# Rework of the kernel's tail: how the two scatter accumulators are added into the result across VectorE and GpSimd, and the order of the final loads and stores

A Trainium2 kernel in raw Bass, reviewed for correctness before it was run.

## The reference

~~~python
import numpy as np
import jax
import jax.numpy as jnp
def _softmax(x, axis=-1):
    return jax.nn.softmax(x, axis=axis)
def _gelu(x):
    return jax.nn.gelu(x, approximate=True)
def _silu(x):
    return jax.nn.silu(x)
def _sigmoid(x):
    return jax.nn.sigmoid(x)
def _layernorm(x, axis=-1, eps=1e-05):
    m = jnp.mean(x, axis=axis, keepdims=True)
    v = jnp.var(x, axis=axis, keepdims=True)
    return (x - m) / jnp.sqrt(v + eps)
def _scatter_add(tgt, idx, src, axis=0):
    return tgt.at[idx].add(src)
def _segment_sum(src, seg, n):
    return jax.ops.segment_sum(src, seg, n)
kernel_name = 'mk_prb_d1_jaxref_r8_c2b5ee'
def setup_inputs(seed: int=0):
    np.random.seed(seed)
    _w = jnp.asarray
    def _L0_attn_setup():
        import jax, jax.numpy as jnp
        import numpy as np
        D_MODEL = 128
        NUM_HEADS = 16
        DEPTH = D_MODEL // NUM_HEADS
        EPS_LN = 0.001
        EPS_QK = 1e-06
        def _split_heads(t):
            B, L, _ = t.shape
            return t.reshape(B, L, NUM_HEADS, DEPTH).transpose(0, 2, 1, 3)
        def _forward(x, Wq, bq, Wk, bk, Wv, bv, Wq2, bq2, Wk2, bk2, Wv2, bv2, Wo, bo, gamma, beta):
            B, L, _ = x.shape
            q = x @ Wq + bq
            k = x @ Wk + bk
            v = x @ Wv + bv
            q = _split_heads(q @ Wq2 + bq2)
            k = _split_heads(k @ Wk2 + bk2)
            v = _split_heads(v @ Wv2 + bv2)
            q = jax.nn.elu(q) + 1.0
            k = jax.nn.elu(k) + 1.0
            S = jnp.einsum('bhld,bhle->bhde', k, q)
            out = jnp.einsum('bhmd,bhde->bhme', v, S)
            qks = jnp.einsum('bhld,bhld->bhl', q, k) + EPS_QK
            out = out / qks[..., None]
            out = out.transpose(0, 2, 1, 3).reshape(B, L, D_MODEL)
            out = out @ Wo + bo
            y = x + out
            mu = jnp.mean(y, axis=-1, keepdims=True)
            var = jnp.var(y, axis=-1, keepdims=True)
            return gamma * (y - mu) * jax.lax.rsqrt(var + EPS_LN) + beta
        key = jax.random.key(seed)
        ks = jax.random.split(key, 16)
        s = 1.0 / np.sqrt(D_MODEL)
        def W(k):
            return jax.random.normal(k, (D_MODEL, D_MODEL), jnp.float32) * s
        def b(k):
            return jnp.zeros((D_MODEL,), jnp.float32)
        return {'x': jax.random.normal(ks[0], (4, 512, D_MODEL), jnp.float32), 'Wq': W(ks[1]), 'bq': b(ks[1]), 'Wk': W(ks[2]), 'bk': b(ks[2]), 'Wv': W(ks[3]), 'bv': b(ks[3]), 'Wq2': W(ks[4]), 'bq2': b(ks[4]), 'Wk2': W(ks[5]), 'bk2': b(ks[5]), 'Wv2': W(ks[6]), 'bv2': b(ks[6]), 'Wo': W(ks[7]), 'bo': b(ks[7]), 'gamma': jnp.ones((D_MODEL,), jnp.float32), 'beta': jnp.zeros((D_MODEL,), jnp.float32)}
    _L0_attn_in = _L0_attn_setup()
    def _L0_ffn_setup():
        import jax, jax.numpy as jnp
        import numpy as np
        TOPK = 8
        NUM_EXPERTS = 64
        FFN = 384
        CAPACITY = 160
        def _swiglu(x, w1, w2):
            h = x @ w1.T
            x1, x2 = jnp.split(h, 2, axis=-1)
            return x1 * jax.nn.silu(x2) @ w2.T
        key = jax.random.key(seed)
        ks = jax.random.split(key, 6)
        B, S, H = (1, 64, 128)
        scale = 0.02
        return {'hidden_states': jax.random.normal(ks[0], (B, S, H), jnp.float32), 'wg': jax.random.normal(ks[1], (NUM_EXPERTS, H), jnp.float32) * scale, 'shared_w1': jax.random.normal(ks[2], (2 * FFN, H), jnp.float32) * scale, 'shared_w2': jax.random.normal(ks[3], (H, FFN), jnp.float32) * scale, 'expert_w1': jax.random.normal(ks[4], (NUM_EXPERTS, 2 * FFN, H), jnp.float32) * scale, 'expert_w2': jax.random.normal(ks[5], (NUM_EXPERTS, H, FFN), jnp.float32) * scale}
    _L0_ffn_in = _L0_ffn_setup()
    _d = {'L0_attn_x': _L0_attn_in['x'], 'L0_attn_Wq': _L0_attn_in['Wq'], 'L0_attn_bq': _L0_attn_in['bq'], 'L0_attn_Wk': _L0_attn_in['Wk'], 'L0_attn_bk': _L0_attn_in['bk'], 'L0_attn_Wv': _L0_attn_in['Wv'], 'L0_attn_bv': _L0_attn_in['bv'], 'L0_attn_Wq2': _L0_attn_in['Wq2'], 'L0_attn_bq2': _L0_attn_in['bq2'], 'L0_attn_Wk2': _L0_attn_in['Wk2'], 'L0_attn_bk2': _L0_attn_in['bk2'], 'L0_attn_Wv2': _L0_attn_in['Wv2'], 'L0_attn_bv2': _L0_attn_in['bv2'], 'L0_attn_Wo': _L0_attn_in['Wo'], 'L0_attn_bo': _L0_attn_in['bo'], 'L0_attn_gamma': _L0_attn_in['gamma'], 'L0_attn_beta': _L0_attn_in['beta'], 'L0_ffn_wg': _L0_ffn_in['wg'], 'L0_ffn_shared_w1': _L0_ffn_in['shared_w1'], 'L0_ffn_shared_w2': _L0_ffn_in['shared_w2'], 'L0_ffn_expert_w1': _L0_ffn_in['expert_w1'], 'L0_ffn_expert_w2': _L0_ffn_in['expert_w2']}
    _x0 = _d['L0_attn_x']
    _d['L0_attn_x'] = jax.random.normal(jax.random.fold_in(jax.random.key(seed), 1), (16, 256, 128), dtype=_x0.dtype)
    del _x0
    return _d
def reference(L0_attn_x, L0_attn_Wq, L0_attn_bq, L0_attn_Wk, L0_attn_bk, L0_attn_Wv, L0_attn_bv, L0_attn_Wq2, L0_attn_bq2, L0_attn_Wk2, L0_attn_bk2, L0_attn_Wv2, L0_attn_bv2, L0_attn_Wo, L0_attn_bo, L0_attn_gamma, L0_attn_beta, L0_ffn_wg, L0_ffn_shared_w1, L0_ffn_shared_w2, L0_ffn_expert_w1, L0_ffn_expert_w2):
    def _L0_attn_ref(x, Wq, bq, Wk, bk, Wv, bv, Wq2, bq2, Wk2, bk2, Wv2, bv2, Wo, bo, gamma, beta):
        import jax, jax.numpy as jnp
        import numpy as np
        D_MODEL = 128
        NUM_HEADS = 16
        DEPTH = D_MODEL // NUM_HEADS
        EPS_LN = 0.001
        EPS_QK = 1e-06
        def _split_heads(t):
            B, L, _ = t.shape
            return t.reshape(B, L, NUM_HEADS, DEPTH).transpose(0, 2, 1, 3)
        def _forward(x, Wq, bq, Wk, bk, Wv, bv, Wq2, bq2, Wk2, bk2, Wv2, bv2, Wo, bo, gamma, beta):
            B, L, _ = x.shape
            q = x @ Wq + bq
            k = x @ Wk + bk
            v = x @ Wv + bv
            q = _split_heads(q @ Wq2 + bq2)
            k = _split_heads(k @ Wk2 + bk2)
            v = _split_heads(v @ Wv2 + bv2)
            q = jax.nn.elu(q) + 1.0
            k = jax.nn.elu(k) + 1.0
            S = jnp.einsum('bhld,bhle->bhde', k, q)
            out = jnp.einsum('bhmd,bhde->bhme', v, S)
            qks = jnp.einsum('bhld,bhld->bhl', q, k) + EPS_QK
            out = out / qks[..., None]
            out = out.transpose(0, 2, 1, 3).reshape(B, L, D_MODEL)
            out = out @ Wo + bo
            y = x + out
            mu = jnp.mean(y, axis=-1, keepdims=True)
            var = jnp.var(y, axis=-1, keepdims=True)
            return gamma * (y - mu) * jax.lax.rsqrt(var + EPS_LN) + beta
        return _forward(x, Wq, bq, Wk, bk, Wv, bv, Wq2, bq2, Wk2, bk2, Wv2, bv2, Wo, bo, gamma, beta)
    def _L0_ffn_ref(hidden_states, wg, shared_w1, shared_w2, expert_w1, expert_w2):
        import jax, jax.numpy as jnp
        import numpy as np
        TOPK = 8
        NUM_EXPERTS = 64
        FFN = 384
        CAPACITY = 160
        def _swiglu(x, w1, w2):
            h = x @ w1.T
            x1, x2 = jnp.split(h, 2, axis=-1)
            return x1 * jax.nn.silu(x2) @ w2.T
        B, S, H = hidden_states.shape
        T = B * S
        x = hidden_states.reshape(T, H)
        shared_out = _swiglu(x, shared_w1, shared_w2)
        logits = x.astype(jnp.float32) @ wg.T
        gates = jax.nn.softmax(logits, axis=-1)
        w_topk, idx_topk = jax.lax.top_k(gates, TOPK)
        denom = jnp.maximum(w_topk.sum(-1, keepdims=True), jnp.finfo(jnp.float32).eps)
        w_topk = w_topk / denom
        A = T * TOPK
        flat_e = idx_topk.reshape(A)
        flat_w = w_topk.reshape(A)
        flat_t = jnp.repeat(jnp.arange(T), TOPK)
        order = jnp.argsort(flat_e)
        se, st, sw = (flat_e[order], flat_t[order], flat_w[order])
        counts = jnp.zeros(NUM_EXPERTS, jnp.int32).at[flat_e].add(1)
        starts = jnp.cumsum(counts) - counts
        rank = jnp.arange(A) - starts[se]
        valid = rank < CAPACITY
        buf = jnp.zeros((NUM_EXPERTS, CAPACITY, H), x.dtype).at[se, rank].set(x[st], mode='drop')
        h = jnp.einsum('ech,efh->ecf', buf, expert_w1)
        x1, x2 = jnp.split(h, 2, axis=-1)
        out = jnp.einsum('ecf,ehf->ech', x1 * jax.nn.silu(x2), expert_w2)
        y = out[se, jnp.clip(rank, 0, CAPACITY - 1)]
        y = jnp.where(valid[:, None], y * sw[:, None].astype(y.dtype), 0.0)
        combined = jnp.zeros((T, H), x.dtype).at[st].add(y)
        return (shared_out + combined).reshape(B, S, H)
    x = L0_attn_x
    xn = _layernorm(x, axis=-1)
    x = x + _L0_attn_ref(xn, L0_attn_Wq, L0_attn_bq, L0_attn_Wk, L0_attn_bk, L0_attn_Wv, L0_attn_bv, L0_attn_Wq2, L0_attn_bq2, L0_attn_Wk2, L0_attn_bk2, L0_attn_Wv2, L0_attn_bv2, L0_attn_Wo, L0_attn_bo, L0_attn_gamma, L0_attn_beta) + _L0_ffn_ref(xn, L0_ffn_wg, L0_ffn_shared_w1, L0_ffn_shared_w2, L0_ffn_expert_w1, L0_ffn_expert_w2)
    return x
_drawn_inputs = setup_inputs
def setup_inputs(seed=0):
    import zlib
    import numpy as np
    out = dict(_drawn_inputs(seed))
    spreads = {'L0_attn_bq': (0.0, 0.8),
     'L0_attn_bk': (0.0, 0.752),
     'L0_attn_bv': (0.0, 0.57),
     'L0_attn_bq2': (0.0, 0.8),
     'L0_attn_bk2': (0.0, 0.8),
     'L0_attn_bv2': (0.0, 0.421),
     'L0_attn_bo': (0.0, 2.0),
     'L0_attn_gamma': (1.0, 0.2),
     'L0_attn_beta': (0.0, 0.655)}
    factors = {'L0_ffn_wg': 8.0,
     'L0_ffn_shared_w1': 8.0,
     'L0_ffn_shared_w2': 8.0,
     'L0_ffn_expert_w1': 8.0,
     'L0_ffn_expert_w2': 8.0}
    for name, (base, spread) in spreads.items():
        noise = np.random.default_rng([zlib.crc32(name.encode()), seed]).standard_normal(out[name].shape)
        drawn = base * np.exp(spread * noise) if base else spread * noise
        out[name] = jnp.asarray(drawn.astype(out[name].dtype))
    for name, factor in factors.items():
        out[name] = (out[name] * factor).astype(out[name].dtype)
    return out
~~~

## The kernel before

This version passed the check below.

Parts that the change does not touch are left out, as marked.

~~~python
import concourse.bass as bass
from concourse import mybir
from contextlib import ExitStack
def at_least(engine, semaphore, count):
    if count > 0:
        engine.wait_ge(semaphore, count)
def block_kernel(nc, x, weights_d, vectors_d, shared_w, expert_w, const_d, out):
    fp32, fp16, bf16, i32 = mybir.dt.float32, mybir.dt.float16, mybir.dt.bfloat16, mybir.dt.int32
    ALU, ACT, AX = mybir.AluOpType, mybir.ActivationFunctionType, mybir.AxisListType
    P = 128
    B, L, D = x.shape
    T = B * L
    NT = T // P
    TB = L // P
    E = expert_w.shape[0]
    M = 4
    NG = E // M
    CAP, TOPK = 160, 8
    REST = CAP - P
    FC = expert_w.shape[2] // P // 3
    ROW = D + E
    H, DH = 16, D // 16
    EPS_LN, EPS_ATT, EPS_QK = 1e-5, 1e-3, 1e-6
    LOW = -3.0e38
    BEHIND = 21
    RB = 4
    NR = NT // RB
    HALF = NT // 2
    WARM = 18
    ROUTED, EARLY, LATE = 4, 8, 10
    assert NG == B and M * NT == P and P + REST == CAP
    unit = {g: EARLY + g for g in range(NG - 3)}
    unit[NG - 1] = EARLY + NG - 3
    assert EARLY + len(unit) + LATE == NT
    pieces = [(0, 8), (8, 16), (16, 24), (24, 28), (28, 32)]
    gated = pieces[:3] + [(24, 32)]
# ... lines 37 to 40 left out
    ups += [('s', unit[NG - 1])]
    ups += [('s', s) for s in range(NT - LATE, NT)]
    up_at = {u: n for n, u in enumerate(ups)}
    downs = [('s', s) for s in range(ROUTED)] + [('fold',), ('fold bias',)] + [('s', s) for s in range(ROUTED, EARLY)]
    for g in range(NG):
        downs += [('e', g - 1, 3)] * (g > 0)
        downs += [('e', g, 0), ('e', g, 1), ('e', g, 2)]
        downs += [('e', g, 3)] * (g == NG - 1) + [('s', unit.get(g))] * (g in unit)
    downs += [('s', s) for s in range(NT - LATE, NT)]
    down_at = {u: n for n, u in enumerate(downs)}
    x_uses = [('rows', r) for r in range(NR)] + [('table', 0), ('table', 1), ('first', 0), ('second', 0)]
    a_uses = [('counts', r) for r in range(NR)] + [('table', 0), ('table', 1)]
    q_uses = [('logits', r) for r in range(NR)]
    v_uses = [('first counts',)]
    for g in range(NG):
        x_uses += [('pair', g)] + [('table', 2)] * (g == 0) + [('table', g + 3)] * (g + 3 < NG) + [('first', g + 1)] * (g + 1 < NG)
        a_uses += [('rest', g - 1), ('sum', g - 1)] * (g > 0) + [('table', 2)] * (g == 0) + [('same', g)] + [('table', g + 3)] * (g + 3 < NG)
        q_uses += [('qk', g)] * (g > 0) + [('out', g), ('project', g)]
        v_uses += [('values', g), ('kq', g), ('out T', g)]
    a_uses += [('rest', NG - 1), ('sum', NG - 1)]
    x_at, a_at, q_at, v_at = ({u: n for n, u in enumerate(uses)} for uses in (x_uses, a_uses, q_uses, v_uses))
    scatters = [(0, 0), (0, 1), (0, 2)]
    for g in range(1, NG):
        scatters += [(g - 1, 3), (g, 0), (g - 1, M), (g, 1), (g, 2)]
    scatters += [(NG - 1, 3), (NG - 1, M)]
    adds_to = {u: max(n, 1) % 2 for n, u in enumerate(scatters)}
    def of_pool(t):
        return t >= 2 * RB and t % RB == RB - 1
    def normalised(end):
        pools = sum(of_pool(t) for t in range(end))
        return end - pools, pools
    QUAD = 4
    ctx = ExitStack()
    with ctx:
        def sb(name, shape, dt=fp32):
            return ctx.enter_context(nc.sbuf_tensor(name, shape, dt))
        def sem(name):
            return ctx.enter_context(nc.semaphore(name))
        def dram(name, shape, dt=fp32):
            return nc.dram_tensor(name, shape, dt, kind="Internal").ap()
        xng = dram("xng", [T + P, ROW])
        cum_d = dram("cum_d", [E, NT, P], fp16)
        acc = [dram(f"acc{k}", [T + P, D]) for k in range(2)]
        cpack = sb("cpack", [P, const_d.shape[1]])
        k = 0
        def const(width):
            nonlocal k
            k += width
            return cpack[:, k - width:k]
        ident, upper_f, before_f = const(P), const(P), const(P)
# ... lines 91 to 111 left out
        shw = sb("shw", [P, 9 * P])
        x_sb = sb("x_sb", [P, NT, D])
        xn = sb("xn", [P, NT, D])
        xT = sb("xT", [P, NT * P])
# ... lines 116 to 131 left out
        thr, cnt = (sb(n, [P, M + 1]) for n in ("thr", "cnt"))
        unused = sb("unused", [P, NR + 2])
        le = sb("le", [P, M + 1, P], fp16)
        nar = sb("nar", [P, P + 2 * (M + 1)])
# ... lines 136 to 143 left out
        with ExitStack() as routing:
            diag = routing.enter_context(nc.sbuf_tensor("diag", [P, NT * (P + 1)], bf16))
            step = routing.enter_context(nc.sbuf_tensor("step", [P, NT, M, NT], bf16))
# ... lines 147 to 159 left out
        bank = [ctx.enter_context(nc.psum_tensor(f"bank{i}", [P, 512], fp32)) for i in range(8)]
        Y, X, A, AQ, AV = bank[3:8]
        s_const, s_w, s_vec, s_shw = sem("const_in"), sem("weights_in"), sem("vectors_in"), sem("shared_in")
        s_ident, s_wg = sem("ident_in"), sem("gate_weights_in")
        x_in = [sem(f"x_in{r}") for r in range(NR)]
        x_first = sem("x_in_first_half")
        acc_set, pad_set, xn_out = [sem(f"acc_set{i}") for i in range(2)], sem("pad_set"), [sem(f"xn_out{r}") for r in range(NR)]
        gw_out = sem("gates_out")
        cum_out = [sem(f"cum_out{r}") for r in range(NR)]
        cumB_in, cumB_clear = [sem(f"counts_in{k}") for k in range(3)], sem("counts_cleared")
        w_in = [[sem(f"expert_up{p}_{m}") for m in range(M)] for p in range(2)]
        wd_in = [[sem(f"expert_down{p}_{m}") for m in range(M)] for p in range(2)]
        g_in = [[sem(f"gathered{p}_{m}") for m in range(M + 1)] for p in range(2)]
        s_sc = [sem(f"scattered{m}") for m in range(M + 1)]
        acc_in = [[sem(f"acc_in{k}_{h}") for h in range(M)] for k in range(2)]
        out_sem = sem("out_done")
        half_set, zeros_set, betas_set, ones_set, cast_done, step_set, diag_set = (sem(n) for n in
            ("half_set", "zeros_set", "betas_set", "ones_set", "cast_done", "step_set", "diag_zeroed"))
# ... lines 178 to 180 left out
        top_ready, left_ready, mask_ready = sem("top_ready"), sem("left_ready"), sem("mask_ready")
        topm_ready, lgm_ready, etop_ready, ex_ready, tsum_ready, wt_ready, gw_ready = (sem(n) for n in
            ("topm_ready", "logits_less_max", "exp_top_ready", "exp_ready", "tsum_ready", "wt_ready", "gw_ready"))
        diag_ready, bounds_done, within_full, cum0_done, qk0_full, qk0_done = (sem(n) for n in
            ("diag_ready", "bounds_done", "first_within_full", "cum0_done", "first_qk_full", "first_qk_done"))
        jb_done, hot_step, table_step, cnt_step, idx_ready = (sem(n) for n in
            ("jb_done", "hot_step", "table_step", "positions_counted", "idx_ready"))
        small_done, v_ready = sem("small_copied"), sem("rest_tokens")
        x_full, x_done, a_full, a_done, q_full, q_done, v_full, v_done, y_full, y_done = (sem(n) for n in
            ("x_full", "x_done", "a_full", "a_done", "q_full", "q_done", "v_full", "v_done", "y_full", "y_done"))
        h2_full, h1_full, si_done, ac_done = sem("h2_full"), sem("h1_full"), sem("silu_done"), sem("act_done")
        xr_done, wr_step, wrest_done = sem("rest_rows_copied"), sem("wrest_step"), sem("wrest_done")
        vrep_ready, dup_step, idxr_ready = sem("vrep_ready"), sem("dup_step"), sem("idx_rest_ready")
        eu_ready, f_ready, qk_ready, qks_step, rq_ready = (sem(n) for n in
            ("eu_ready", "f_ready", "qk_product", "qks_step", "rq_ready"))
        y_stat, y_aggr, var2_ready, rstd2_ready, yg_ready, res_done = (sem(n) for n in
            ("y_stat", "y_aggr", "var2_ready", "rstd2_ready", "yg_ready", "res_done"))
        std2_ready, last_ready = sem("std2_ready"), sem("last_rstd2_ready")
        sum_done, both_done, fin_done = sem("first_added"), sem("accumulators_added"), sem("fin_done")
        block = ctx.enter_context(nc.Block())
        xr = x.rearrange("b (j p) d -> p (b j) d", p=P)
        xng_x = xng[0:T, 0:D].rearrange("(p n) d -> p n d", n=NT)
        xng_g = xng[0:T, D:ROW].rearrange("(p n) d -> p n d", n=NT)
        acc_n = [a[0:T, :].rearrange("(p n) d -> p n d", n=NT) for a in acc]
        out_n = out[0:T, :].rearrange("(n p) d -> p n d", p=P)
        def tiles(r):
            return slice(RB * r, RB * r + RB)
        def wait_normalised(engine, end):
            by_act, by_pool = normalised(end)
            engine.wait_ge(xn_ready, by_act)
            at_least(engine, xp_ready, by_pool)
        def h_view(n, which, width):
            return bank[(2 * n + 2 - which) % 3][:, 0:FC * width].rearrange("p (c n) -> p c n", c=FC)
        N_ACC = -(-((T + P) * D // P) // 1024)
        NA = NT // M
        def acc_back(k, r):
            h = RB * r // NA
            return ew[k][h][:, 0:NA * D].rearrange("p (n d) -> p n d", d=D)[:, RB * r - NA * h:RB * r - NA * h + RB, :]
        @block.sync
        def _(sp):
            def x_block(r):
                first = RB // 2 if r == 0 else 0
                sp.dma_start(x_sb[:, RB * r + first:RB * r + RB, :], xr[:, RB * r + first:RB * r + RB, :]).then_inc(x_in[r], 16)
            def up_weights(g, m):
                sp.dma_start(ew[g % 2][m][:, 0:6 * P], expert_w[M * g + m, :, 0:6 * P]).then_inc(w_in[g % 2][m], 16)
            def down_weights(g, m):
                sp.dma_start(ew[g % 2][m][:, 6 * P:], expert_w[M * g + m, :, 6 * P:]).then_inc(wd_in[g % 2][m], 16)
            sp.dma_start(x_sb[:, 0:RB // 2, :], xr[:, 0:RB // 2, :]).then_inc(x_first, 16)
            x_block(0)
            sp.dma_start(cpack[:, 0:P], const_d[:, 0:P]).then_inc(s_ident, 16)
# ... lines 231 to 245 left out
            def fill(i, k):
                flat = acc[i].rearrange("(p r) d -> p (r d)", p=P)
                n = min(1024, flat.shape[1] - k)
                sp.dma_start(flat[:, k:k + n], (betas, zeros)[i][:, 0:n]).then_inc(acc_set[i], 16)
            def counts_in(q):
# ... lines 251 to 255 left out
            def cum_store(r):
                sp.wait_ge(a_done, a_at['counts', r] + 1)
                sp.dma_start(cum_d[:, tiles(r), :], cum[:, r % 4, :, :]).then_inc(cum_out[r], 16)
            def gates_store(h):
                sp.wait_ge(gw_ready, h + 1)
                n = slice(*gated[h])
                sp.dma_start(xng_g[:, n, :], lg[:, n, :]).then_inc(gw_out, 16)
            for r in range(NR):
                wait_normalised(sp, RB * (r + 1))
                sp.dma_start(xng_x[:, tiles(r), :], xn[:, tiles(r), :]).then_inc(xn_out[r], 16)
                if r == 2:
                    sp.wait_ge(zeros_set, 1)
# ... lines 268 to 273 left out
            for h in range(len(gated)):
                gates_store(h)
            cum_store(NR - 1)
            sp.wait_ge(cumB_clear, 16)
            for r in range(NR):
                sp.wait_ge(cum_out[r], 16)
            for q in range(1, 3):
                counts_in(q)
            sp.wait_ge(betas_set, 1)
            for k in range(0, 1024 * N_ACC, 1024):
                sp.wait_ge(h1_full, up_at['e', 0, min(k // 1024, 2)] + 1)
                fill(0, k)
                if k == 0:
                    counts_in(3)
            for g in range(NG - 1):
# ... lines 289 to 297 left out
                sp.wait_ge(h1_full, up_at['e', g, 2] + 1)
                up_weights(g + 1, 2)
                sp.wait_ge(y_full, down_at['e', g, 1] + 1)
                down_weights(g + 1, 1)
                sp.wait_ge(h1_full, up_at['s', unit[g]] + 1 if g in unit else up_at['e', g, 2] + 1)
                up_weights(g + 1, 3)
                sp.wait_ge(h1_full, up_at['e', g, 3] + 1)
                down_weights(g + 1, 2)
                sp.wait_ge(y_full, down_at['e', g, 2] + 1)
                down_weights(g + 1, 3)
            def acc_landed(k):
                sp.wait_ge(a_full, a_at['rest', NG - 2 + k] + 1)
                for g, m in [u for u in scatters if adds_to[u] == k][-M - 1:]:
                    sp.wait_ge(s_sc[m], 16 * (g + 1))
            def acc_load(k, h):
                n = slice(NA * h, NA * h + NA)
                sp.dma_start(ew[k][h][:, 0:NA * D].rearrange("p (n d) -> p n d", d=D), acc_n[k][:, n, :]).then_inc(acc_in[k][h], 16)
            acc_landed(0)
            for h in range(M):
                acc_load(0, h)
            acc_landed(1)
            for h in range(M):
                acc_load(1, h)
            for k in range(0, NR, 2):
                sp.wait_ge(fin_done, k + 1)
                sp.dma_start(out_n[:, tiles(k), :], x_sb[:, tiles(k), :]).then_inc(out_sem, 16)
            sp.wait_ge(y_done, down_at['s', NT - 1] + 1)
            sp.dma_start(out_n[:, NT - 1:NT, :], x_sb[:, NT - 1:NT, :]).then_inc(out_sem, 16)
            sp.wait_ge(out_sem, 16 * (NR + 1))
        @block.gpsimd
        def _(pool):
            pool.memset(half[:, :], -0.5).then_inc(half_set, 1)
            pool.memset(step[:, :, :, :].rearrange("p i m j -> p (i m j)").bitcast(fp32), 1.0 + 127 / 2 ** 16).then_inc(step_set, 1)
            pool.memset(mask[:, 0, :], 0.0).then_inc(step_set, 1)
            def rstd_of(n, k):
                pool.wait_ge(var_ready, 2 * k + 2)
                pool.tensor_tensor(rstd[:, n], var[:, n], half[:, 0:n.stop - n.start], ALU.pow).then_inc(rstd_ready, 1)
                pool.wait_ge(rstd_ready, k + 1)
                pool.tensor_tensor(nb[:, n], negm[:, n], rstd[:, n], ALU.mult).then_inc(nb_ready, 1)
            def row_rstd(r):
                rstd_of(tiles(r), r + 1)
            def normalise(r):
                t = RB * r + RB - 1
                pool.wait_ge(nb_ready, r + 2)
                pool.tensor_scalar(xn[:, t, :], x_sb[:, t, :], rstd[:, t:t + 1], nb[:, t:t + 1], ALU.mult, ALU.add).then_inc(xp_ready, 1)
            def clear(k):
                n = NT * (P + 1) // 3
                pool.memset(diag[:, n * k:n * k + n].bitcast(fp32), 0.0).then_inc(diag_set, 1)
            def gates(h):
                n = slice(*gated[h])
                w = n.stop - n.start
                pool.wait_ge(ex_ready, h + 1 + (h == 3))
                pool.wait_ge(wt_ready, h + 1)
                pool.tensor_tensor(lg[:, n, :], lg[:, n, :], wt[:, n].unsqueeze(2).to_broadcast([P, w, E]), ALU.mult).then_inc(gw_ready, 1)
            def less_max(k):
                n = slice(*pieces[k])
                w = n.stop - n.start
                pool.wait_ge(left_ready, n.stop)
# ... lines 356 to 362 left out
            def offset(a):
                n = slice(TB * a, TB * a + TB)
                pool.wait_ge(s_vec, 16)
                pool.wait_ge(xn_out[(TB * a + TB - 1) // RB], 16)
                pool.wait_ge(x_full, x_at['rows', (TB * a + TB - 1) // RB] + 1)
                pool.tensor_tensor(xn[:, n, :], xn[:, n, :], bo_b.unsqueeze(1).to_broadcast([P, TB, D]), ALU.add).then_inc(xb_ready, 1)
            pool.wait_ge(half_set, 1)
            rstd_of(slice(0, RB // 2), 0)
            rstd_of(slice(RB // 2, RB), 1)
            row_rstd(1)
            row_rstd(2)
# ... lines 374 to 411 left out
            offset(1)
            for r in range(NR):
                pool.wait_ge(xn_out[r], 16)
            pool.wait_ge(gw_out, 16 * len(gated))
            pool.wait_ge(pad_set, 16)
            def gather(g, m):
# ... lines 418 to 423 left out
                elif g > 1:
                    pool.wait_ge(y_done, down_at['e', g - 2, m] + 1)
                pool.indirect_dma_start(out=gath[:, p, m, :], out_offset=None, in_=xng,
                                        in_offset=bass.IndirectOffsetOnAxis(ap=idx_g[:, g % 5, m:m + 1], axis=0)
                                        ).then_inc(g_in[p][m], 16)
            def scatter(g, m):
# ... lines 430 to 435 left out
                if m < M:
                    pool.wait_ge(y_done, down_at['e', g, m] + 1)
                    src, idx = ys[:, m, :], idx_g[:, g % 5, m:m + 1]
                else:
# ... lines 440 to 458 left out
                if g > 0:
                    scatter(g - 1, M)
                scatter(g, 1)
                if g + 2 < NG:
                    gather(g + 2, 1)
                scatter(g, 2)
                if g + 2 < NG:
                    gather(g + 2, 2)
            for m in (3, M):
                scatter(NG - 1, m)
            n = slice(TB * (B - 1), TB * B)
            pool.wait_ge(var2_ready, B)
            pool.tensor_tensor(rstd2[:, n], var2[:, n], half[:, 0:TB], ALU.pow).then_inc(last_ready, 1)
            for r in range(4):
                pool.wait_ge(acc_in[0][RB * r // NA], 16)
                pool.wait_ge(res_done, RB * (r + 1))
                pool.wait_ge(y_done, down_at['s', RB * r + RB - 1] + 1)
                pool.tensor_tensor(x_sb[:, tiles(r), :], x_sb[:, tiles(r), :], acc_back(0, r), ALU.add).then_inc(sum_done, 1)
            for r in range(4, NR):
                pool.wait_ge(acc_in[0][RB * r // NA], 16)
                pool.wait_ge(acc_in[1][RB * r // NA], 16)
                pool.tensor_tensor(acc_back(0, r), acc_back(0, r), acc_back(1, r), ALU.add).then_inc(both_done, 1)
        @block.scalar
        def _(act):
            def load_silu():
                act.activation(scrap[:, 0:1], half[:, 0:1], ACT.Silu)
            def load_exp():
                act.activation(scrap[:, 1:2], half[:, 0:1], ACT.Exp)
            def normalise(r):
                for t in range(RB * r, RB * r + RB - of_pool(RB * r + RB - 1)):
                    act.wait_ge(nb_ready, r + 1 + (t >= RB // 2))
                    act.activation(xn[:, t, :], x_sb[:, t, :], ACT.Identity, scale=rstd[:, t:t + 1], bias=nb[:, t:t + 1]).then_inc(xn_ready, 1)
            def rows_copy(r):
                act.wait_ge(x_full, x_at['rows', r] + 1)
                act.activation(xT[:, r * RB * P:(r + 1) * RB * P], X[:, :], ACT.Copy).then_inc(x_done, 1)
            def logits_copy(r):
                act.wait_ge(q_full, q_at['logits', r] + 1)
                act.activation(lg[:, tiles(r), :].rearrange("p j e -> p (j e)"), AQ[:, 0:RB * E], ACT.Copy).then_inc(q_done, 1)
            def cum_copy(r):
                act.wait_ge(a_full, a_at['counts', r] + 1)
# ... lines 499 to 506 left out
            def exps(k):
                n = slice(*pieces[k])
                act.wait_ge(topm_ready, k + 1)
                act.activation(topm[:, n, :], topm[:, n, :], ACT.Exp).then_inc(etop_ready, 1)
# ... lines 511 to 532 left out
            def y_copy(g, m):
                act.wait_ge(y_full, down_at['e', g, m] + 1)
                at_least(act, s_sc[m], 16 * g)
                act.activation(ys[:, m, :], Y[:, 0:P], ACT.Copy,
                               scale=gath[:, g % 2, m, D + M * g + m:D + M * g + m + 1]).then_inc(y_done, 1)
            def rest_copy(g):
                act.wait_ge(wrest_done, g + 1)
# ... lines 540 to 562 left out
            def attention_std(k):
                end = min(QUAD * (k + 1), B - 1)
                n = slice(QUAD * TB * k, TB * end)
                act.wait_ge(var2_ready, end)
# ... lines 567 to 572 left out
            for r in range(NR):
# ... lines 574 to 581 left out
                else:
                    cum_copy(r - 1)
                if r + 1 < NR:
                    rows_copy(r + 1)
                if r + 2 < NR:
                    normalise(r + 2)
                if r == 4:
                    act.wait_ge(y_full, down_at['fold',] + 1)
                    act.activation(wqkv[:, :], Y[:, 0:3 * D], ACT.Copy).then_inc(y_done, 1)
                if r == 4:
                    exps(0)
# ... lines 593 to 604 left out
            act.activation(cum0[:, :], bank[1][:, 0:P], ACT.Copy).then_inc(cum0_done, 1)
            cum_copy(NR - 1)
            silu(('s', 4))
            values_copy(0)
# ... lines 609 to 640 left out
                    y_copy(g, 2)
                if g in unit:
                    silu(('s', unit[g]))
                if g + 3 < NG:
                    narrow_copy(g + 3)
                if g < NG - 1:
                    silu(('e', g, 3))
                    out_copy(g + 1)
                    y_copy(g, 2)
                    first_copy(g + 1)
                if g in (3, 7, 11, 14):
                    attention_std(g // QUAD)
                    load_silu()
            y_copy(NG - 1, 3)
            rest_copy(NG - 1)
            sum_copy(NG - 1)
            for s in range(NT - LATE, NT):
                silu(('s', s))
            for k in range(1, NR, 2):
                n = slice(RB * k, min(RB * k + RB, NT - 1))
                act.wait_ge(fin_done, k + 1)
                act.dma_start(out_n[:, n, :], x_sb[:, n, :]).then_inc(out_sem, 16)
        @block.vector
        def _(dve):
            dve.memset(ones[:, :], 1.0).then_inc(ones_set, 1)
            def statistics_of(n):
                for t in range(n.start, n.stop):
                    dve.bn_stats(st[:, t, :], x_sb[:, t, :]).then_inc(stat_d, 1)
                dve.wait_ge(stat_d, n.stop)
                for t in range(n.start, n.stop):
                    dve.bn_aggr(mv[:, t, :], st[:, t, :]).then_inc(aggr_d, 1)
                dve.wait_ge(aggr_d, n.stop)
                dve.tensor_scalar(var[:, n], mv[:, n, 1], EPS_LN, None, ALU.add).then_inc(var_ready, 1)
                dve.tensor_scalar(negm[:, n], mv[:, n, 0], -1.0, None, ALU.mult).then_inc(var_ready, 1)
            def statistics(r):
                dve.wait_ge(x_in[r], 16)
                statistics_of(tiles(r))
            def shared_mul(s):
                n = up_at['s', s]
                dve.wait_ge(si_done, n + 1)
                dve.wait_ge(h1_full, n + 1)
                if s > 1:
                    dve.wait_ge(y_full, down_at['s', s - 2] + 1)
                dve.tensor_tensor(acs[:, s % 2, :, :], si[:, n % 2, :, 0:P], h_view(n, 1, P), ALU.mult).then_inc(ac_done, 1)
            def expert_mul(g, m):
                n = up_at['e', g, m]
                dve.wait_ge(si_done, n + 1)
                dve.wait_ge(h1_full, n + 1)
                if g > 1:
                    dve.wait_ge(a_full, a_at['rest', g - 2] + 1)
                dve.tensor_tensor(ac[:, g % 2, m, :, :], si[:, n % 2, :, :], h_view(n, 1, CAP), ALU.mult).then_inc(ac_done, 1)
            def shared_add(s):
                dve.wait_ge(y_full, down_at['s', s] + 1)
                wait_normalised(dve, s + 1)
                if s >= BEHIND:
                    dve.wait_ge(res_done, s + 1)
                if s == NT - 1:
                    dve.wait_ge(fin_done, NR)
                where = X if s >= NT - LATE and s % 2 == 1 else Y
                dve.tensor_tensor(x_sb[:, s, :], x_sb[:, s, :], where[:, 0:P], ALU.add).then_inc(y_done, 1)
            def shared_add4(s):
                dve.wait_ge(y_full, down_at['s', s + RB - 1] + 1)
                wait_normalised(dve, s + RB)
                n = slice(s, s + RB)
                dve.tensor_tensor(x_sb[:, n, :], x_sb[:, n, :], Y[:, :].rearrange("p (j d) -> p j d", d=D), ALU.add).then_inc(y_done, RB)
            def largest(r):
                dve.wait_ge(q_done, q_at['logits', r] + 1)
                for t in range(RB * r, RB * r + RB):
                    dve.max(top[:, t, :], lg[:, t, :]).then_inc(top_ready, 1)
            def chosen(r):
                dve.wait_ge(top_ready, RB * (r + 1))
                for j in range(RB):
                    dve.match_replace(left[:, j, :], top[:, RB * r + j, :], lg[:, RB * r + j, :], LOW).then_inc(left_ready, 1)
                dve.wait_ge(left_ready, RB * (r + 1))
                dve.tensor_scalar(mask[:, RB * r + 1:RB * r + RB + 1, :].rearrange("p n e -> p (n e)"), left[:, :, :].rearrange("p n e -> p (n e)"),
                                  LOW / 3, None, ALU.is_lt, ALU.add, accum_out=unused[:, r:r + 1]).then_inc(mask_ready, 1)
            def diagonal(first, end):
                dve.wait_ge(mask_ready, end // RB)
                dve.wait_ge(diag_set, 3)
                dve.tensor_scalar(diag[:, :].rearrange("p (n k) -> p n k", k=P + 1)[:, first:end, 0:P].rearrange("p n (m j) -> p n m j", m=M)[:, :, :, 0],
                                  mask[:, first + 1:end + 1, 0:M], 1.0, None, ALU.mult, ALU.add, accum_out=unused[:, NR + 1:NR + 2]).then_inc(diag_ready, 1)
            def weights_of(h):
                n = slice(*gated[h])
                dve.wait_ge(etop_ready, h + 1 + (h == 3))
                dve.tensor_reduce(tsum[:, n], topm[:, n, :], AX.X, ALU.add).then_inc(tsum_ready, 1)
                dve.wait_ge(tsum_ready, h + 1)
                dve.reciprocal(wt[:, n], tsum[:, n]).then_inc(wt_ready, 1)
            def fold_bias():
                dve.wait_ge(y_full, down_at['fold bias',] + 1)
                dve.wait_ge(s_vec, 16)
                dve.scalar_tensor_tensor(bqk1[:, :], Y[:, 0:2 * D], 1.0, vpack[:, 0:2 * D], ALU.add, ALU.add).then_inc(fold_done, 1)
                dve.tensor_tensor(bvc[:, :], Y[:, 2 * D:2 * D + 1], bcol[:, 3:4], ALU.add).then_inc(y_done, 1)
            def own_counts():
                dve.wait_ge(v_full, v_at['first counts',] + 1)
# ... lines 735 to 738 left out
            def table_hot(q):
                if q > 0:
                    dve.wait_ge(x_full, x_at['table', q - 1] + 1)
                else:
                    dve.wait_ge(bounds_done, 1)
                    dve.wait_ge(brep_done, 1)
                dve.tensor_scalar(ge[:, :], slot[:, :], base[:, q:q + 1], None, ALU.is_ge, ALU.add, accum_out=unused[:, NR:NR + 1]).then_inc(hot_step, 1)
                first = 4 + 3 * (q - 1) if q > 0 else 0
                dve.wait_ge(hot_step, first + 1)
# ... lines 748 to 827 left out
            def features(a):
# ... lines 829 to 831 left out
                dve.scalar_tensor_tensor(f[:, :, :].rearrange("p j n -> p (j n)"), eu[:, :, :].rearrange("p j n -> p (j n)"), 1.0,
                                         u1[:, :, :].rearrange("p j n -> p (j n)"), ALU.min, ALU.max).then_inc(f_ready, 1)
            def qk_product(a):
                dve.wait_ge(f_ready, a + 1)
# ... lines 836 to 880 left out
            def finish(a):
# ... lines 882 to 894 left out
                if TB * a < BEHIND:
                    dve.wait_ge(y_done, down_at['s', min(TB * a + TB, BEHIND) - 1] + 1)
                for j in range(TB):
                    t = TB * a + j
                    dve.scalar_tensor_tensor(x_sb[:, t, :], yg[:, j, :], rstd2[:, t:t + 1], x_sb[:, t, :], ALU.mult, ALU.add).then_inc(res_done, 1)
            dve.wait_ge(x_first, 16)
            statistics_of(slice(0, RB // 2))
# ... lines 902 to 927 left out
            table_hot(0)
            shared_mul(4)
            table_compare(0)
            table_tokens(0)
            shared_mul(5)
            features(0)
            shared_mul(6)
            heads(0)
            qk_product(0)
            table_hot(1)
            qk_sum(0)
            qk_inverse(0)
            shared_mul(7)
            attention_scale(0)
            table_compare(1)
# ... lines 943 to 945 left out
            for g in range(NG):
# ... lines 947 to 986 left out
                if g in unit:
                    shared_mul(unit[g])
                if a < B and g in unit:
                    attention_scale(a)
                if g == NG - 2:
                    finish(g - QUAD + 1)
                if g + 3 < NG:
                    table_compare(g + 3)
                if g < NG - 1:
                    expert_mul(g, 3)
                if g + 3 < NG:
                    table_tokens(g + 3)
                if a < B:
                    attention_y(a)
                if g == NG - 1:
                    finish(NG - 3)
                if g in unit:
                    shared_add(unit[g])
                if g == 0:
                    attention_stats(0)
                if a < B:
                    attention_stats(a)
            def add_second(r):
                dve.wait_ge(acc_in[1][RB * r // NA], 16)
                dve.wait_ge(sum_done, r + 1)
                dve.tensor_tensor(x_sb[:, tiles(r), :], x_sb[:, tiles(r), :], acc_back(1, r), ALU.add).then_inc(fin_done, 1)
            def add_both(r):
                dve.wait_ge(both_done, r - 3)
                dve.wait_ge(res_done, RB * (r + 1))
                dve.wait_ge(y_done, down_at['s', min(RB * r + RB, NT - 1) - 1] + 1)
                dve.tensor_tensor(x_sb[:, tiles(r), :], x_sb[:, tiles(r), :], acc_back(0, r), ALU.add).then_inc(fin_done, 1)
            finish(NG - 2)
            for s in range(NT - LATE, 28):
                shared_mul(s)
                if s == 24:
                    finish(NG - 1)
                shared_add(s)
            shared_mul(28)
            add_second(0)
            add_second(1)
            shared_add(28)
            shared_mul(29)
            add_second(2)
            add_second(3)
            shared_mul(30)
            add_both(4)
            shared_add(29)
            shared_mul(31)
            add_both(5)
            shared_add(30)
            add_both(6)
            add_both(7)
            shared_add(31)
        @block.tensor
        def _(pe):
            def rows_up(r):
                at_least(pe, x_done, x_at['rows', r])
                for j in range(RB):
                    if r == 0 or j == 0:
                        wait_normalised(pe, j + 1 if r == 0 else RB * (r + 1))
                    last = pe.transpose(X[:, j * P:(j + 1) * P], xn[:, RB * r + j, :], ident)
                last.then_inc(x_full, 1)
            def logits(r):
                pe.wait_ge(x_done, x_at['rows', r] + 1)
                if r == 0:
                    pe.wait_ge(s_wg, 16)
                at_least(pe, q_done, q_at['logits', r])
                for j in range(RB):
                    t = RB * r + j
                    last = pe.matmul(AQ[:, j * E:(j + 1) * E], xT[:, t * P:(t + 1) * P], wg_s[:, :], start=True, stop=True)
# ... lines 1057 to 1065 left out
            def first_counts(r):
# ... lines 1067 to 1069 left out
                for n in range(RB * r, RB * r + RB):
# ... lines 1071 to 1073 left out
                    within = pe.matmul(bank[1][:, 0:P], diag[:, P * n:P * n + P], upper[:, :], start=first, stop=end)
                if r == NR - 1:
                    counted.then_inc(v_full, 1)
                    within.then_inc(within_full, 1)
            def fold_weights():
                pe.wait_ge(y_done, down_at['fold',])
                pe.matmul(Y[:, 0:D], wqT_s, w2_s[:, 0, :], start=True, stop=True)
                pe.matmul(Y[:, D:2 * D], wkT_s, w2_s[:, 1, :], start=True, stop=True)
                pe.matmul(Y[:, 2 * D:3 * D], wvT_s, w2_s[:, 2, :], start=True, stop=True).then_inc(y_full, 1)
            def fold_bias():
                pe.wait_ge(brep_done, 4)
                pe.wait_ge(y_done, down_at['fold bias',])
                for k in range(2):
                    pe.matmul(Y[:, k * D:(k + 1) * D], brep[:, k, :], w2_s[:, k, :], start=True, stop=True)
# ... lines 1088 to 1101 left out
            def shared_down(s):
                early, late = s < EARLY, s >= NT - LATE
                k = s % RB if early else 0
                where = X if late and s % 2 == 1 else Y
                pe.wait_ge(ac_done, up_at['s', s] + 1)
                if s == NT - LATE + 1:
                    pe.wait_ge(x_done, x_at['pair', NG - 1] + 1)
                at_least(pe, y_done, down_at['s', s - k] if early else down_at['s', s] - (s > NT - LATE))
                for c in range(FC):
                    last = pe.matmul(where[:, k * P:(k + 1) * P], acs[:, s % 2, c, :], shw[:, (2 * FC + c) * P:(2 * FC + c + 1) * P],
# ... lines 1112 to 1169 left out
            def down(g, m):
                pe.wait_ge(ac_done, up_at['e', g, m] + 1)
                pe.wait_ge(y_done, down_at['e', g, m])
                pe.wait_ge(wd_in[g % 2][m], 16 * (g // 2) + 16)
                for c in range(FC):
# ... lines 1175 to 1193 left out
            def queries_keys(a):
                if a == 0:
                    pe.wait_ge(y_done, down_at['fold',] + 1)
                    pe.wait_ge(ac_done, ROUTED)
                else:
# ... lines 1199 to 1347 left out
def kernel(**inputs):
# ... lines 1349 to 1353 left out
    P, M = 128, 4
    x = a['L0_attn_x']
    B, L, D = x.shape
    NT = B * L // P
# ... lines 1358 to 1390 left out
    for n, v in arrays.items():
        v = _np.ascontiguousarray(v)
        given[f"in_{n}"] = v
        args.append(nc.dram_tensor(f"in_{n}", v.shape, _mybir.dt.from_np(v.dtype), kind="ExternalInput").ap())
    args.append(nc.dram_tensor("out_0", (B * L + P, D), _mybir.dt.float32, kind="ExternalOutput").ap())
# ... lines 1396 to 1399 left out
~~~

## The change

The change shortens the end of the kernel. Row blocks 4 to 7 now take the first accumulator on the vector engine, between the last shared-expert units, and the second accumulator soon after. GpSimd completes blocks 2 and 3 by itself. The accumulator loads fetch the late blocks first, and each output store starts when its own block is complete.

~~~diff
--- before.py
+++ after.py
@@ -68,8 +68,9 @@
         return t >= 2 * RB and t % RB == RB - 1
     def normalised(end):
         pools = sum(of_pool(t) for t in range(end))
         return end - pools, pools
+    finals = (4, 5, 6, 7, 0, 1)
     QUAD = 4
     ctx = ExitStack()
     with ctx:
         def sb(name, shape, dt=fp32):
@@ -195,9 +196,9 @@
             ("eu_ready", "f_ready", "qk_product", "qks_step", "rq_ready"))
         y_stat, y_aggr, var2_ready, rstd2_ready, yg_ready, res_done = (sem(n) for n in
             ("y_stat", "y_aggr", "var2_ready", "rstd2_ready", "yg_ready", "res_done"))
         std2_ready, last_ready = sem("std2_ready"), sem("last_rstd2_ready")
-        sum_done, both_done, fin_done = sem("first_added"), sem("accumulators_added"), sem("fin_done")
+        sum_done, first_done, fin_done, fin_pool = sem("first_added_by_pool"), sem("first_added"), sem("fin_done"), sem("fin_by_pool")
         block = ctx.enter_context(nc.Block())
         xr = x.rearrange("b (j p) d -> p (b j) d", p=P)
         xng_x = xng[0:T, 0:D].rearrange("(p n) d -> p n d", n=NT)
         xng_g = xng[0:T, D:ROW].rearrange("(p n) d -> p n d", n=NT)
@@ -312,16 +313,18 @@
             def acc_load(k, h):
                 n = slice(NA * h, NA * h + NA)
                 sp.dma_start(ew[k][h][:, 0:NA * D].rearrange("p (n d) -> p n d", d=D), acc_n[k][:, n, :]).then_inc(acc_in[k][h], 16)
             acc_landed(0)
-            for h in range(M):
+            for h in (2, 3, 0, 1):
                 acc_load(0, h)
             acc_landed(1)
-            for h in range(M):
+            for h in (2, 3, 0, 1):
                 acc_load(1, h)
-            for k in range(0, NR, 2):
-                sp.wait_ge(fin_done, k + 1)
-                sp.dma_start(out_n[:, tiles(k), :], x_sb[:, tiles(k), :]).then_inc(out_sem, 16)
+            for r in (4, 6, 0):
+                sp.wait_ge(fin_done, finals.index(r) + 1)
+                sp.dma_start(out_n[:, tiles(r), :], x_sb[:, tiles(r), :]).then_inc(out_sem, 16)
+            sp.wait_ge(fin_pool, 2)
+            sp.dma_start(out_n[:, tiles(3), :], x_sb[:, tiles(3), :]).then_inc(out_sem, 16)
             sp.wait_ge(y_done, down_at['s', NT - 1] + 1)
             sp.dma_start(out_n[:, NT - 1:NT, :], x_sb[:, NT - 1:NT, :]).then_inc(out_sem, 16)
             sp.wait_ge(out_sem, 16 * (NR + 1))
         @block.gpsimd
@@ -473,12 +476,12 @@
                 pool.wait_ge(acc_in[0][RB * r // NA], 16)
                 pool.wait_ge(res_done, RB * (r + 1))
                 pool.wait_ge(y_done, down_at['s', RB * r + RB - 1] + 1)
                 pool.tensor_tensor(x_sb[:, tiles(r), :], x_sb[:, tiles(r), :], acc_back(0, r), ALU.add).then_inc(sum_done, 1)
-            for r in range(4, NR):
-                pool.wait_ge(acc_in[0][RB * r // NA], 16)
+            for r in (2, 3):
                 pool.wait_ge(acc_in[1][RB * r // NA], 16)
-                pool.tensor_tensor(acc_back(0, r), acc_back(0, r), acc_back(1, r), ALU.add).then_inc(both_done, 1)
+                pool.wait_ge(sum_done, r + 1)
+                pool.tensor_tensor(x_sb[:, tiles(r), :], x_sb[:, tiles(r), :], acc_back(1, r), ALU.add).then_inc(fin_pool, 1)
         @block.scalar
         def _(act):
             def load_silu():
                 act.activation(scrap[:, 0:1], half[:, 0:1], ACT.Silu)
@@ -655,12 +658,17 @@
             rest_copy(NG - 1)
             sum_copy(NG - 1)
             for s in range(NT - LATE, NT):
                 silu(('s', s))
-            for k in range(1, NR, 2):
-                n = slice(RB * k, min(RB * k + RB, NT - 1))
-                act.wait_ge(fin_done, k + 1)
-                act.dma_start(out_n[:, n, :], x_sb[:, n, :]).then_inc(out_sem, 16)
+            act.wait_ge(fin_done, finals.index(5) + 1)
+            act.dma_start(out_n[:, tiles(5), :], x_sb[:, tiles(5), :]).then_inc(out_sem, 16)
+            act.wait_ge(fin_pool, 1)
+            act.dma_start(out_n[:, tiles(2), :], x_sb[:, tiles(2), :]).then_inc(out_sem, 16)
+            act.wait_ge(fin_done, finals.index(7) + 1)
+            act.wait_ge(y_done, down_at['s', NT - 2] + 1)
+            act.dma_start(out_n[:, NT - RB:NT - 1, :], x_sb[:, NT - RB:NT - 1, :]).then_inc(out_sem, 16)
+            act.wait_ge(fin_done, finals.index(1) + 1)
+            act.dma_start(out_n[:, tiles(1), :], x_sb[:, tiles(1), :]).then_inc(out_sem, 16)
         @block.vector
         def _(dve):
             dve.memset(ones[:, :], 1.0).then_inc(ones_set, 1)
             def statistics_of(n):
@@ -688,15 +696,18 @@
                 dve.wait_ge(h1_full, n + 1)
                 if g > 1:
                     dve.wait_ge(a_full, a_at['rest', g - 2] + 1)
                 dve.tensor_tensor(ac[:, g % 2, m, :, :], si[:, n % 2, :, :], h_view(n, 1, CAP), ALU.mult).then_inc(ac_done, 1)
+            first_by, second_by = 26, 29
             def shared_add(s):
                 dve.wait_ge(y_full, down_at['s', s] + 1)
                 wait_normalised(dve, s + 1)
                 if s >= BEHIND:
                     dve.wait_ge(res_done, s + 1)
-                if s == NT - 1:
-                    dve.wait_ge(fin_done, NR)
+                if s >= first_by:
+                    dve.wait_ge(first_done, s // RB - 3)
+                if s >= second_by:
+                    dve.wait_ge(fin_done, finals.index(7) + 1)
                 where = X if s >= NT - LATE and s % 2 == 1 else Y
                 dve.tensor_tensor(x_sb[:, s, :], x_sb[:, s, :], where[:, 0:P], ALU.add).then_inc(y_done, 1)
             def shared_add4(s):
                 dve.wait_ge(y_full, down_at['s', s + RB - 1] + 1)
@@ -1005,38 +1016,50 @@
                 if g == 0:
                     attention_stats(0)
                 if a < B:
                     attention_stats(a)
-            def add_second(r):
+            def add_first(r, added):
+                dve.wait_ge(acc_in[0][RB * r // NA], 16)
+                dve.wait_ge(res_done, RB * (r + 1))
+                dve.wait_ge(y_done, down_at['s', added] + 1)
+                dve.tensor_tensor(x_sb[:, tiles(r), :], x_sb[:, tiles(r), :], acc_back(0, r), ALU.add).then_inc(first_done, 1)
+            def add_second(r, added):
                 dve.wait_ge(acc_in[1][RB * r // NA], 16)
-                dve.wait_ge(sum_done, r + 1)
+                if r < 4:
+                    dve.wait_ge(sum_done, r + 1)
+                else:
+                    dve.wait_ge(first_done, r - 3)
+                dve.wait_ge(y_done, down_at['s', added] + 1)
                 dve.tensor_tensor(x_sb[:, tiles(r), :], x_sb[:, tiles(r), :], acc_back(1, r), ALU.add).then_inc(fin_done, 1)
-            def add_both(r):
-                dve.wait_ge(both_done, r - 3)
-                dve.wait_ge(res_done, RB * (r + 1))
-                dve.wait_ge(y_done, down_at['s', min(RB * r + RB, NT - 1) - 1] + 1)
-                dve.tensor_tensor(x_sb[:, tiles(r), :], x_sb[:, tiles(r), :], acc_back(0, r), ALU.add).then_inc(fin_done, 1)
             finish(NG - 2)
-            for s in range(NT - LATE, 28):
+            for s in range(NT - LATE, 25):
                 shared_mul(s)
                 if s == 24:
                     finish(NG - 1)
                 shared_add(s)
+            shared_mul(25)
+            add_first(4, 24)
+            shared_add(25)
+            shared_mul(26)
+            add_first(5, 25)
+            add_first(6, 25)
+            shared_add(26)
+            shared_mul(27)
+            add_first(7, 26)
+            shared_add(27)
             shared_mul(28)
-            add_second(0)
-            add_second(1)
+            add_second(4, 27)
+            add_second(5, 27)
             shared_add(28)
             shared_mul(29)
-            add_second(2)
-            add_second(3)
+            add_second(6, 28)
+            add_second(7, 28)
             shared_mul(30)
-            add_both(4)
+            add_second(0, 28)
+            shared_mul(31)
             shared_add(29)
-            shared_mul(31)
-            add_both(5)
             shared_add(30)
-            add_both(6)
-            add_both(7)
+            add_second(1, 30)
             shared_add(31)
         @block.tensor
         def _(pe):
             def rows_up(r):
~~~

## The check

The check is the build for the chip, then a run in the instruction-level simulator with its race detector on. The run must end, and the outputs must be finite and agree with the reference within bounds. The ways it can end:

A. it passes
B. a data race: two accesses to the same memory (SBUF, PSUM or DRAM) that nothing orders, a PSUM bank conflict among them
C. a semaphore race: a wait that different increments can meet, or an increment or clear that is not ordered with a wait and can change what the wait sees
D. deadlock or hang: instructions wait on each other for ever, whether the build finds the cycle, the simulator stops, or the run times out
E. NaN or inf turns up in an output or on the way
F. wrong values: finite, but they differ from the reference by more than the check allows
G. a read of memory that was never written or still holds another tile's data, or an access out of bounds
H. the build refuses the kernel: no space, an operand or instruction that the hardware rules do not allow, or a check of the builder such as low-precision accumulation
I. the chip stops the program with an error

## The review, before the run

Sizes: NT=32, RB=4, NR=8, NA=8, so `acc_back(k, r)` reads `ew[k][r//2]`. The late shared units are s=22..31.

**Coverage.** Pool adds acc0 to blocks 0–3 and `add_first` adds it to 4–7. Pool adds acc1 to blocks 2 and 3, and `add_second` adds it to 4,5,6,7,0,1. Each block gets each accumulator once. `shared_mul` and `shared_add` still run once for every s in 22..31, and `finish(14)` and `finish(15)` run once.

**`x_sb` hazards on VectorE.**
- `add_first(4, 24)` and `add_first(5, 25)` wait for `res_done` 20 and 24 and for `y_done` past tiles 16–23. Safe.
- `add_first(6, 25)` touches tiles 24–27 after the adds of 24 and 25. The adds of 26 and 27 wait `first_done >= s // RB - 3` = 3, which is the third increment. Safe.
- `add_first(7, 26)` precedes every add to 28–31. Those adds wait `first_done >= 4`, and `res_done` 32 covers `finish`.
- `add_second(6, 28)` waits `first_done >= 3` and `y_done` through 28, so 26 and 27 are in.
- `add_second(7, 28)` waits `first_done >= 4` and the add of 28. The adds of 29–31 wait `fin_done >= finals.index(7) + 1` = 4, and block 7 is the fourth `add_second` issued.

**Pool against VectorE.** `add_second(0)` and `add_second(1)` wait `sum_done` 1 and 2. Pool's second adds wait `sum_done` 3 and 4 and `acc_in[1][1]`. VectorE does not touch tiles 8–15 at that stage. Pool no longer writes `acc_back(0, r)`, so both engines only read `ew`.

**Accumulator loads.** The order `(2, 3, 0, 1)` stays behind the same `acc_landed(k)`, which clears all four slots and waits for the last scatters. Every reader waits on its own `acc_in[k][h]`, which has one DMA behind it.

**Stores.** `fin_done` rises in the order 4,5,6,7,0,1, matching `finals`. SP stores blocks 4, 6, 0, 3 and tile 31. ACT stores 5, 2, tiles 28–30 and block 1. That is nine DMAs against `16 * (NR + 1)`. Tiles 28–30 also wait `y_done` of s=30, and tile 31 waits for s=31. No block is written after its store is released.

**Deadlock.** This deserves the least trust, because `shared_mul(31)` now precedes `shared_add(29)` and the PE's late order is only partly shown.
- `shared_mul(31)` needs `y_full` of down(29), plus up(31) and its silu.
- down(29) waits `y_done >= down_at['s', 29] - 1`, so only adds through 27, and mul(29). Both are earlier on VectorE.
- down(30) needs the add of 28 and mul(30), also earlier.
- Only down(31) needs the add of 29, and it needs mul(31) anyway, so it cannot stand before up(31).
- By `h_view`'s three-bank rotation, up(31) reuses banks released by mul(29) and silu(30).

No cycle appears. `acs[s % 2]` is guarded by the `y_full` wait for s-2. Down(30) into `Y` and the add of 29 from `X` use different banks.

The earlier stall at `add_first(4)` waits for `acc_in[0][2]`. That load depends on scatters and group-14/15 work ahead of the late units. By program order the group-15 scatters are issued before Pool's `last_ready` increment, which appears to be what `finish(15)` consumes. The VectorE operations that Pool and ACT waits depend on do not wait for the stores.

**Semaphores.** One net semaphore is added. The visible lists come to about 145 with three lines hidden, against the 256 on the core, of which some are reserved. `first_done` and `fin_done` are raised by VectorE only, and `sum_done` and `fin_pool` by Pool only, so thresholds name one operation. The late `y_done` increments come from VectorE alone.

**Shapes and numerics.** Operands are the same fp32 SBUF blocks as before. Only the order of the additions changes, so differences are rounding. All values read have been written.

Chances: A 91%, B 3%, C 1%, D 2%, E 0.5%, F 1%, G 0.5%, H 0.5%, I 0.5%.

Forecast: A

## The result

The version passed the check. It also gave the right result on a Trainium2 chip.

## An earlier try

An earlier version of this change failed with a data race:

~~~text
RaceCondition: Single-core race (core 0)
READ(x_sb) without proper synchronization with prior op WRITE(x_sb) which is DVE instruction #897, but this READ is only synchronized with DVE instructions through #895.
Prior Instruction I-4429 : DVE TensorTensor wait:S[y_done]>=92 out=[dt.float32@x_sb_set+3072:[[4096, 128], [1, 512]]] in=[dt.float32@x_sb_set+3072:[[4096, 128], [1, 512]], dt.float32@ew0_3_set:[[1152, 128], [1, 512]]] op=AluOpType.add  update:S[first_added]++1
Current Instruction I-4434 : DVE TensorTensor wait:S[res_done]>=27 out=[dt.float32@x_sb_set+3328:[[4096, 128], [1, 128]]] in=[dt.float32@x_sb_set+3328:[[4096, 128], [1, 128]], dt.float32@bank3_set:[[512, 128], [1, 128]]] op=AluOpType.add  update:S[y_done]++1
~~~

From that version to this one:

~~~diff
--- before.py
+++ after.py
@@ -691,19 +691,19 @@
                     dve.wait_ge(y_full, down_at['s', s - 2] + 1)
                 dve.tensor_tensor(acs[:, s % 2, :, :], si[:, n % 2, :, 0:P], h_view(n, 1, P), ALU.mult).then_inc(ac_done, 1)
             def expert_mul(g, m):
                 n = up_at['e', g, m]
                 dve.wait_ge(si_done, n + 1)
                 dve.wait_ge(h1_full, n + 1)
                 if g > 1:
                     dve.wait_ge(a_full, a_at['rest', g - 2] + 1)
                 dve.tensor_tensor(ac[:, g % 2, m, :, :], si[:, n % 2, :, :], h_view(n, 1, CAP), ALU.mult).then_inc(ac_done, 1)
-            first_by, second_by = 27, 29
+            first_by, second_by = 26, 29
             def shared_add(s):
                 dve.wait_ge(y_full, down_at['s', s] + 1)
                 wait_normalised(dve, s + 1)
                 if s >= BEHIND:
                     dve.wait_ge(res_done, s + 1)
                 if s >= first_by:
                     dve.wait_ge(first_done, s // RB - 3)
                 if s >= second_by:
                     dve.wait_ge(fin_done, finals.index(7) + 1)
~~~

## Why

**The add of tile 26 and the first accumulator.** The earlier try decides this place. `add_first(6, 25)` reads and writes `x_sb` tiles 24 to 27 in place, and `shared_add(26)` then updates tile 26. The report's offsets agree, since 3072 = 24·128 and 3328 = 26·128. Both run on VectorE and the add comes later in code, yet the detector counted program order as no protection.

With `first_by, second_by = 27, 29`, the add of 26 skipped the wait on `first_done`. Its remaining waits do not cover the update. The `y_full` wait reaches back only to `shared_mul(26)`, because `shared_down` waits for that product on `ac_done`. Both `add_first` calls stand after that product.

With 26, the wait is `first_done` ≥ 26 // 4 − 3 = 3. Increments come in the order of blocks 4, 5, 6, 7, so the third is block 6. Tile 27 gets the same threshold. Tiles 24 and 25 need no such wait. Their adds come before `add_first(6, 25)`, which waits for `y_done` ≥ 92, the count after the add of 25.

**Block 7.** The adds of 28 to 31 wait for `first_done` ≥ 4, the increment of block 7. `add_second(7, 28)` waits for the same count and for the add of 28 (`y_done` ≥ 95). It stands before the adds of 29, 30 and 31, which wait with `dve.wait_ge(fin_done, finals.index(7) + 1)`, that is 4. `fin_done` rises in the order 4, 5, 6, 7, 0, 1, so the fourth increment is block 7. As far as the printed code shows, a `second_by` of 30 would have left the add of 29 with the same kind of gap: its `y_full` reaches back to `shared_mul(29)`, which stands before `add_second(7, 28)` (not run).

**Block 6's second add.** `add_second(6, 28)` waits for `first_done` ≥ 3 and `y_done` ≥ 95, so the adds of 26 and 27 have finished.

**Blocks 0 to 3.** GpSimd raises `sum_done` in block order. VectorE takes blocks 0 and 1 after counts 1 and 2. GpSimd takes blocks 2 and 3 after counts 3 and 4, with its own `fin_pool`. The old in-place sum into `acc_back(0, r)` is gone, so the loaded accumulators are only read.

**Stores.** Each store waits for the last write of its tiles. Tiles 28 to 30 wait for both `fin_done` ≥ 4 and `y_done` ≥ 97, the add of 30. SP issues five stores and ACT four, which makes the nine that `16 * (NR + 1)` expects.

**The moved product.** In VectorE's code `shared_mul(31)` stands before `shared_add(29)`. It waits for the `y_full` of down(29), which needs `shared_mul(29)` and `y_done` ≥ 94. The add of 27 reaches 94, and both stand earlier on VectorE. Nothing visible makes `shared_mul(31)` wait for a later VectorE instruction.

**Not settled.** The TensorE order of the late units and the body of `finish` are only partly printed. That they close no cycle rests on the passing run. Only the threshold 27 was shown to fail. No run shows another wait removed, and no timing is shown.

## On a chip

The chip run gave the right result, but it does not show whether an unlucky interleaving exists that neither run met. The Trainium skill's page on VectorE perf modes says its DRAIN does not make a same-engine read-after-write safe, so the `first_done` wait that closes the reported gap can matter on silicon too; no chip run of the earlier try is shown. The new GpSimd adds can contend with VectorE's adds that have two SBUF inputs for the shared SBUF port, which by the Trainium skill's SBUF page blocks one engine and so costs time; no timing is shown.

## The review in hindsight

The forecast was right. The deciding step was "The adds of 26 and 27 wait `first_done >= s // RB - 3` = 3, which is the third increment." It put numbers on the exact pair that the earlier try got wrong: it stated that the wait applies to tile 26 and, under `add_first(6, 25)`, that the threshold is the third increment. The check on tiles 29 to 31 against `fin_done` 4 was done the same way.

The review said that its deadlock argument deserved the least trust, though its chances put a data race (3%) above a deadlock (2%); the one shown failure lay in the same-engine ordering of `x_sb`. It closed that ordering but did not mark `first_by` as a value with no slack, although one higher breaks it. Its deadlock argument partly rested on an "appears" about `finish(15)`, whose body is partly left out.

## What to carry to other kernels

When in-place updates of one buffer overlap at different granularities, four-tile blocks here and single tiles there, list for each tile every update and find the wait between each neighbouring pair, even on one engine. Check the first index at which a conditional wait applies against the first tile that the wider update covers and that is touched again later. Where one counter serves several blocks, write out the order of its increments and match each threshold to the block it stands for.
